# A change to a kernel

A Trainium2 kernel in raw Bass. Each change is traced through the code before it is run; then its result is given, and at the end why.

## The inputs

The reference program's inputs, by name, type and shape:

~~~text
x: float32 [1024, 128]
src: int32 [32768]
dst: int32 [32768]
edge_attr_64: float32 [32768, 64]
L0_gnn_mW1: float32 [320, 256]
L0_gnn_mb1: float32 [256]
L0_gnn_mW2: float32 [256, 256]
L0_gnn_mb2: float32 [256]
L0_gnn_mW3: float32 [256, 128]
L0_gnn_mb3: float32 [128]
L0_gnn_uW1: float32 [384, 256]
L0_gnn_ub1: float32 [256]
L0_gnn_uW2: float32 [256, 256]
L0_gnn_ub2: float32 [256]
L0_gnn_uW3: float32 [256, 128]
L0_gnn_ub3: float32 [128]
L1_gnn_W: float32 [128, 128]
L1_gnn_b: float32 [128]
~~~

## The kernel

This version passes the check below. Parts that the changes do not touch are left out, as marked.

~~~python
from contextlib import ExitStack
import concourse.bass as bass
from concourse import mybir
P = 128
ALU = mybir.AluOpType
ACT = mybir.ActivationFunctionType
F32 = mybir.dt.float32
F32R = mybir.dt.float32r
BF16 = mybir.dt.bfloat16
F16 = mybir.dt.float16
I32 = mybir.dt.int32
AX_X = mybir.AxisListType.X
LN_EPS = 1e-5
def gnn_preln_kernel(nc, x, src_cols, dst_cols, edge_attr_t, mW1, mb1, mW2, mb2_cols, mW3, mb3,
                     uW1, ub1_cols, uW2, ub2_cols, uW3, ub3, gcn_W, gcn_b, out):
    N, D = x.shape
    TILES = src_cols.shape[1]
    ED = edge_attr_t.shape[0]
    H = mW2.shape[0]
    NC = N // P
    KH = H // P
    GT = 4
    GE = GT * P
    GROUPS = TILES // GT
    HB = 512
    NH = N // HB
    HC = NC // NH
    halves_by_m = [(n, m) for n in range(NH) for m in range(KH)]
    VT = 10
    NW = 32
    WD = N // NW
    WK = WD * NC
    KR, KN, KP = 3, 86, 88
    MORE = NW * TILES
    WARM = 12
    PAD = 2 * VT
    HOT = 2
    PAIR_ATT = 32
    DR, DN, DP = 3, 342, 344
    IN_ROWS = (0, 2)
    assert D == P and 2 * ED == P and H == 2 * P and GROUPS % 2 == 0
    table_a = nc.dram_tensor("table_a", [N, H], F32).ap()
    table_b = nc.dram_tensor("table_b", [N, H], F32).ap()
    with ExitStack() as ctx:
        def sb(name, shape, dt=F32):
            return ctx.enter_context(nc.sbuf_tensor(name, shape, dt))
        def sem(name):
            return ctx.enter_context(nc.semaphore(name))
        bank = [ctx.enter_context(nc.psum_tensor(f"bank{i}", [P, HB], F32)) for i in range(8)]
# ... lines 50 to 54 left out
        u1_bank = [bank[2:4], bank[4:6]]
        u2_bank = [bank[6:8], bank[0:2]]
        u3_bank = bank[2:4]
        h2t_bank = bank[4:6]
        xw_bank = bank[6:8]
        agg_bank = bank[0:4]
        x_sb = sb("x_sb", [P, NC, D])
        ends_i = sb("ends_i", [P, 2, TILES], I32)
        src_i, dst_i = ends_i[:, 0, :], ends_i[:, 1, :]
# ... lines 64 to 76 left out
        gw_sb = sb("gw_sb", [P, D])
        gb_all = sb("gb_all", [P, D])
        iota_h = sb("iota_h", [P, DR * DN], F16)
        ident = sb("ident", [P, P])
        ones_col = sb("ones_col", [P, 1])
        w2_hi = sb("w2_hi", [P, KH, H], F32R)
# ... lines 83 to 87 left out
        mv = sb("mv", [P, NC, 2])
        root = sb("root", [P, 2, NC])
        inv_root = sb("inv_root", [P, 2, NC])
        rstd, dinv = inv_root[:, 0, :], inv_root[:, 1, :]
        h_sb = sb("h_sb", [P, NC, D])
# ... lines 93 to 113 left out
        rows_i = sb("rows_i", [1, 2 * NW], I32)
# ... lines 115 to 122 left out
        ct_sb = sb("ct_sb", [P, NC, N])
# ... lines 124 to 128 left out
        deg_in = sb("deg_in", [P, NC])
        cnt = sb("cnt", [P, NC])
        cb3 = sb("cb3", [P, NC, D])
        e_raw = sb("e_raw", [P, 2, GE])
        h1_hi = sb("h1_hi", [P, 2, KH, GE], F32R)
        h1_lo = sb("h1_lo", [P, 2, KH, GE], F32R)
        h2_sb = sb("h2_sb", [P, KH, GE])
        m_hi = sb("m_hi", [P, 2, GT, D], F32R)
        m_lo = sb("m_lo", [P, 2, GT, D], F32R)
        inc = sb("inc", [P, GT, DR * DN], F32R)
        dist = sb("dist", [P, GT, DR * DP], F16)
        h_hi, h_lo = inc[:, 2, 0:N], inc[:, 3, 0:N]
        w1_hi, w1_lo = inc[:, 1, 0:2 * H], inc[:, 1, 2 * H:4 * H]
        iota_f = ct_sb[:, 0, :]
        xb_sb = x_sb
        h_t = cb3[:, :, :].rearrange("p c d -> p (c d)")
        tab_all = tab_sb[:, :, :, :].rearrange("p c t n -> p (c t n)")
        got = tab_all.rearrange("p (b t s n) -> p b t s n", b=2, t=GT, s=2)
        u_a = tab_all[:, 0:KH * N].rearrange("p (k n) -> p k n", k=KH)
        sum_t = tab_all[:, KH * N:KH * N + N]
        x1_sb = tab_all[:, KH * N + N:KH * N + 2 * N].rearrange("p (c d) -> p c d", c=NC)
        tail_sb = oh_key[:, :, :, :, :].rearrange("p h t r n -> p (h t r n)").bitcast(F32)
        y_sb = tail_sb[:, 0:N].rearrange("p (c d) -> p c d", c=NC)
        o_sb = tail_sb[:, N:2 * N].rearrange("p (c d) -> p c d", c=NC)
        ld_x = [sem("ld_x0"), sem("ld_x1")]
        ld_idx = sem("ld_idx")
        ld_w1 = sem("ld_w1")
# ... lines 156 to 163 left out
        h_ready = sem("h_ready")
# ... lines 165 to 194 left out
        into_ready = sem("into_ready")
# ... lines 196 to 205 left out
        z2_psum = sem("z2_psum")
# ... lines 207 to 215 left out
        u1_added = sem("u1_added")
# ... lines 217 to 221 left out
        var2_ready = sem("var2_ready")
        std2_ready = sem("std2_ready")
        h2n_ready = sem("h2n_ready")
        h2t_psum = sem("h2t_psum")
        h2t_ready = sem("h2t_ready")
        xw_psum = sem("xw_psum")
        y_ready = sem("y_ready")
        agg_psum = sem("agg_psum")
        pre_ready = sem("pre_ready")
        gelu_ready = sem("gelu_ready")
        out_ready = sem("out_ready")
        stored = sem("stored")
        block = ctx.enter_context(nc.Block())
        def exists(g):
            return not isinstance(g, int) or 0 <= g < GROUPS
        def wait(engine, semaphore, value):
            if not isinstance(value, int) or value > 0:
                engine.wait_ge(semaphore, value)
        LAST_W = 2 * (NW - 1)
        def made_in(i):
            return 0 <= i and i + 1 < NW
        def summed_in(b, i):
            return b == 0 and 0 <= i < NW
        FIRST = -2
        def is_first(g):
            return isinstance(g, int) and g == 0
        def run_groups(engine, group, start, after=None):
            for g in range(start, GROUPS + 1):
                group(g, g % 2, g // 2)
                if after and g in after:
                    after[g]()
        @block.sync
        def _(sp):
            for n in range(NH):
                sp.dma_start(x_sb[:, n * HC:(n + 1) * HC, :],
                             x[n * HB:(n + 1) * HB, :].rearrange("(c p) d -> p c d", p=P)).then_inc(ld_x[n], 16)
            sp.dma_start(w1_sb[:, :, :], mW1[0:2 * D, :].rearrange("(k p) n -> p k n", p=P)).then_inc(ld_w1, 16)
            sp.dma_start(u1_sb[:, :, :], uW1.rearrange("(k p) n -> p k n", p=P)).then_inc(ld_u, 16)
            sp.dma_start(w2_sb[:, :, :], mW2.rearrange("(k p) n -> p k n", p=P)).then_inc(ld_u, 16)
            sp.dma_start(dst_i, dst_cols).then_inc(ld_idx, 16)
            sp.dma_start(src_i, src_cols).then_inc(ld_idx, 16)
            sp.dma_start(b1_all[:, :], mb1.partition_broadcast(P)).then_inc(ld_b1, 16)
            loads = [
                (w1e_sb[0:ED, :], mW1[2 * D:2 * D + ED, :]),
                (w1e_sb[ED:P, :], mW1[2 * D:2 * D + ED, :]),
                (ub1_sb[:, :], ub1_cols),
                (b2_sb[:, :], mb2_cols),
                (w3_sb[:, :, :], mW3.rearrange("(k p) n -> p k n", p=P)),
                (b3_all[:, :], mb3.partition_broadcast(P)),
                (u2_sb[:, :, :], uW2.rearrange("(k p) n -> p k n", p=P)),
                (ub2_sb[:, :], ub2_cols),
                (u3_sb[:, :, :], uW3.rearrange("(k p) n -> p k n", p=P)),
                (ub3_all[:, :], ub3.partition_broadcast(P)),
                (gw_sb[:, :], gcn_W),
                (gb_all[:, :], gcn_b.partition_broadcast(P)),
            ]
            for to, frm in loads:
                sp.dma_start(to, frm).then_inc(ld_w, 16)
            def load_edges(g, b):
                cols = edge_attr_t[:, bass.ds(g * GE, GE)]
                sp.dma_start(e_raw[0:ED, b, :], cols).then_inc(e_loaded[b], 16)
                sp.dma_start(e_raw[ED:P, b, :], cols).then_inc(e_loaded[b], 16)
            load_edges(0, 0)
            load_edges(1, 1)
            for pair in range(NC // 2):
                sp.wait_ge(tab_a_ready, pair + 1)
                rows = slice(2 * pair * P, 2 * (pair + 1) * P)
                sp.dma_start(table_a[rows, :].rearrange("(c p) n -> p c n", p=P),
                             tab_sb[:, 2 * pair:2 * pair + 2, 0, :]).then_inc(tab_a_stored, 16)
            for pair in range(NC // 2):
                sp.wait_ge(tab_b_ready, pair + 1)
                rows = slice(2 * pair * P, 2 * (pair + 1) * P)
                sp.dma_start(table_b[rows, :].rearrange("(c p) n -> p c n", p=P),
                             tab_sb[:, 2 * pair:2 * pair + 2, 1, :]).then_inc(tab_b_stored, 16)
            for i in range(GROUPS // 2 - 1):
                for b in range(2):
                    sp.wait_ge(z1t_psum, KH * (2 * i + b) + KH)
                    load_edges(2 * i + b + 2, b)
            for pair in range(NC // 2):
                sp.wait_ge(out_ready, pair + 1)
                rows = slice(2 * pair * P, 2 * (pair + 1) * P)
                sp.dma_start(out[rows, :].rearrange("(c p) d -> p c d", p=P),
                             o_sb[:, 2 * pair:2 * pair + 2, :]).then_inc(stored, 16)
            sp.wait_ge(stored, 16 * NC // 2)
        @block.gpsimd
        def _(pool):
            steps = [0]
            def step(ins):
                steps[0] += 1
                ins.then_inc(pool_step, 1)
                pool.wait_ge(pool_step, steps[0])
# ... lines 313 to 342 left out
            def gather_a(g, t):
                b, tile = g % 2, g * GT + t
                nc.gpsimd.indirect_dma_start(
                    got[:, b, t, 0, :], None, table_a,
                    bass.IndirectOffsetOnAxis(ap=ends_i[:, 0, tile:tile + 1], axis=0),
                ).then_inc(ga_done[b][t], 16)
            def gather_b(g, t):
                b, tile = g % 2, g * GT + t
                nc.gpsimd.indirect_dma_start(
                    got[:, b, t, 1, :], None, table_b,
                    bass.IndirectOffsetOnAxis(ap=ends_i[:, 1, tile:tile + 1], axis=0),
                ).then_inc(gb_done[b][t], 16)
            for t in range(GT):
                gather_a(0, t)
            pool.wait_ge(tab_b_stored, 16 * NC // 2)
            for t in range(GT):
                gather_b(0, t)
            for g in range(1, GROUPS):
                if g >= 2:
                    pool.wait_ge(z1t_psum, KH * (g - 1))
                for t in range(GT):
                    gather_a(g, t)
                    gather_b(g, t)
            pool.wait_ge(ld_w, 16 * 12)
            nc.gpsimd.tensor_tensor(xb_sb[:, :, :], x_sb[:, :, :],
                                    ub3_all[:, :].unsqueeze(1).broadcast_to([P, NC, D]), ALU.add).then_inc(xb_ready, 1)
        @block.tensor
        def _(pe):
            pe.wait_ge(consts_pool, 7)
            def turn_ends():
                pe.wait_ge(ends_ready, 1)
                for half in range(2):
                    mm = nc.tensor.transpose(bank[6][:, half * P:(half + 1) * P], dst_f[:, half * P:(half + 1) * P], ident[:, :])
                mm.then_inc(ends_turned, 1)
# ... lines 377 to 385 left out
            def turn_starts():
                pe.wait_ge(lo_ready, 1)
                nc.tensor.matmul(bank[6][0:1, 0:NW], lo_c[:, :], ident[0:NW, 0:NW], start=True, stop=True,
                                 skip_group_check=True)
                nc.tensor.matmul(bank[6][0:1, NW:2 * NW], more_c[:, :], upto[:, :], start=False, stop=True,
                                 skip_group_check=True).then_inc(lo_psum, 1)
            def keep_busy(times):
                for _ in range(times):
                    nc.tensor.matmul(bank[5][:, 0:P], ident[:, :], ident[:, :], start=True, stop=True)
# ... lines 395 to 488 left out
            def window(w):
                pe.wait_ge(w_hot, 2 * w + 2)
                wait(pe, w_out, w)
                for j in range(VT):
                    mm = nc.tensor.matmul(bank[2][:, 0:KR * KN], oh_low[:, w % HOT, j, :], oh_key[:, w % HOT, j, :, 0:KN],
                                          start=(j == 0), stop=(j == VT - 1), skip_group_check=True)
                mm.then_inc(w_psum, 1)
            def more_windows():
                pe.wait_ge(w_out, NW)
                visits = pe.value_load(rows_i[0:1, 2 * NW - 1:2 * NW], min_val=1, max_val=MORE)
                with pe.Fori(0, visits) as v:
                    pe.wait_ge(more_hot, v + 1)
                    nc.tensor.matmul(bank[2][:, 0:KR * KN], oh_low[:, 0, 0, :], oh_key[:, 0, 0, :, 0:KN],
                                     start=True, stop=True, skip_group_check=True).then_inc(more_psum, 1)
            def count_ends():
                pe.wait_ge(into_ready, 1)
                for c in range(NC):
                    mm = nc.tensor.matmul(bank[2][:, HB // 2 + HC * 4 + c:HB // 2 + HC * 4 + c + 1], into_part[:, c * P:(c + 1) * P], ones_col[:, :],
                                          start=(c == 0), stop=True, skip_group_check=True)
                mm.then_inc(into_psum, 1)
            def add_bias_of_sums():
                pe.wait_ge(cb3_ready, 1)
                for c in range(NC):
                    mm = nc.tensor.matmul(acc_bank[c // 4][:, (c % 4) * P:(c % 4 + 1) * P], cb3[:, c, :], ident[:, :],
                                          start=False, stop=(c % 4 == 3), skip_group_check=True)
                    if c % 4 == 3:
                        mm.then_inc(sums_ready, 1)
            def group(g, b, i):
                now, nxt, past = exists(g), exists(g + 1), exists(g - 1)
                if now:
                    second_layer(g, b, 0)
                    second_layer(g, b, 1)
                if g == LAST_W + 1:
                    more_windows()
                if nxt:
                    first_layer(g + 1, 1 - b, i + b, 0)
                if past:
                    scatter(g - 1, 1 - b, 0)
                if nxt:
                    first_layer(g + 1, 1 - b, i + b, 1)
                if now:
                    messages(g)
                if g == LAST_W + 1:
                    count_ends()
                if summed_in(b, i):
                    window(i)
                if past:
                    scatter(g - 1, 1 - b, 1)
                    scatter(g - 1, 1 - b, 2)
                    scatter(g - 1, 1 - b, 3)
# ... lines 539 to 545 left out
            for n, m in halves_by_m:
                if m == 0:
                    pe.wait_ge(sum_ready[n], 1)
                nc.tensor.matmul(u1_bank[n][m][:, :], u1_sb[:, 1, m * P:(m + 1) * P], sum_t[:, n * HB:(n + 1) * HB],
                                 start=True, stop=True).then_inc(u1_psum, 1)
            def update_second(n, m):
                if m == 0:
                    pe.wait_ge(u1_ready, KH * (n + 1))
                for kk in range(KH):
                    mm = nc.tensor.matmul(u2_bank[n][m][:, :], u2_sb[:, kk, m * P:(m + 1) * P],
                                          uh_sb[:, kk, n * HB:(n + 1) * HB], start=(kk == 0), stop=(kk == KH - 1))
                mm.then_inc(u2_psum, 1)
            def update_third(n):
                pe.wait_ge(u2_ready, KH * (n + 1))
                for c in range(n * HC, (n + 1) * HC):
                    for kk in range(KH):
                        mm = nc.tensor.matmul(u3_bank[n][:, (c % HC) * D:(c % HC + 1) * D],
                                              u_a[:, kk, c * P:(c + 1) * P], u3_sb[:, kk, :],
                                              start=(kk == 0 and c % HC == 0), stop=(kk == KH - 1), skip_group_check=True)
                mm.then_inc(u3_psum, 1)
# ... lines 566 to 568 left out
            update_third(0)
            update_second(1, 1)
            update_third(1)
            def turn_h(n):
                pe.wait_ge(h2n_ready, n + 1)
                for c in range(n * HC, (n + 1) * HC):
                    mm = nc.tensor.transpose(h2t_bank[n][:, (c % HC) * P:(c % HC + 1) * P], h_sb[:, c, :], ident[:, :])
                mm.then_inc(h2t_psum, 1)
            def times_w(n):
                pe.wait_ge(h2t_ready, n + 1)
                for c in range(n * HC, (n + 1) * HC):
                    mm = nc.tensor.matmul(xw_bank[n][:, (c % HC) * D:(c % HC + 1) * D], h_t[:, c * P:(c + 1) * P],
                                          gw_sb[:, :], start=(c % HC == 0), stop=True, skip_group_check=True)
                mm.then_inc(xw_psum, 1)
            def aggregate(n, chunks):
                pe.wait_ge(y_ready, n + 1)
                for c in chunks:
                    for s in range(n * HC, (n + 1) * HC):
                        mm = nc.tensor.matmul(agg_bank[c // 2][:, (c % 2) * D:(c % 2 + 1) * D],
                                              ct_sb[:, s, c * P:(c + 1) * P], y_sb[:, s, :],
                                              start=(s == 0 and c % 2 == 0), stop=(s == NC - 1), skip_group_check=True)
                    if n == NH - 1:
                        mm.then_inc(agg_psum, 1)
            turn_h(0)
            times_w(0)
            aggregate(0, range(2))
            turn_h(1)
            aggregate(0, range(2, NC - 2))
            times_w(1)
            aggregate(0, range(NC - 2, NC))
            aggregate(1, range(NC))
        @block.scalar
        def _(act):
            for n in range(NH):
                half, cols = slice(n * HC, (n + 1) * HC), slice(n * H, (n + 1) * H)
                act.wait_ge(var_ready, n + 1)
                nc.scalar.activation(root[:, 0, half], root[:, 0, half], ACT.Sqrt).then_inc(std_ready, 1)
                if n == 0:
                    act.wait_ge(ld_w1, 16)
                nc.scalar.copy(w1_hi[:, cols], w1_sb[:, n, :]).then_inc(w_hi_ready, 1)
            act.wait_ge(ld_u, 32)
            nc.scalar.activation(u_node[:, 1, :], u1_sb[:, 2, :], ACT.Copy, scale=-1.0).then_inc(u_node_ready, 1)
            nc.scalar.copy(w2_hi[:, :, :], w2_sb[:, :, :]).then_inc(w_hi_ready, 1)
            for n in range(NH):
                act.wait_ge(ht_psum, n + 1)
                nc.scalar.activation(h_hi[:, n * HB:(n + 1) * HB], bank[n][:, :], ACT.Relu).then_inc(h_hi_ready, 1)
            for pair in range(NC // 2):
                act.wait_ge(tab_psum, pair + 1)
                nc.scalar.copy(tab_sb[:, 2 * pair:2 * pair + 2, 0, :],
                               tab_bank[pair][:, :].rearrange("p (c n) -> p c n", c=2)).then_inc(tab_a_ready, 1)
            def relu_first(g, b, k):
                act.wait_ge(z1t_psum, KH * g + k + 1)
                wait(act, z2_psum, 2 * g - 2)
                nc.scalar.activation(h1_hi[:, b, k, :], z1t_bank[k][:, :], ACT.Relu).then_inc(h1_hi_ready, 1)
            def relu_second(g, m):
                act.wait_ge(z2_psum, 2 * g + m + 1)
                wait(act, m_psum, g)
                nc.scalar.activation(h2_sb[:, m, :], z2_bank[m][:, :], ACT.Relu, bias=b2_sb[:, m:m + 1]).then_inc(h2_ready, 1)
            def distance(g, t):
                wait(act, inc_ready, GT * g + (t - 3))
                to, of = dist[:, t, 0:N], iota_h[:, 0:N]
                if t in IN_ROWS:
                    to = dist[:, t, :].rearrange("p (r n) -> p r n", r=DR)[:, :, 0:DN]
                    of = iota_h[:, :].rearrange("p (r n) -> p r n", r=DR)
                nc.scalar.activation(to, of, ACT.Abs,
                                     bias=neg_mid[:, bass.ds(g * GT + t, 1)]).then_inc(dist_ready, 1)
            def high_messages(g, b):
                act.wait_ge(m_psum, g + 1)
                wait(act, scattered, GT * (g - 1))
                nc.scalar.copy(m_hi[:, b, :, :].rearrange("p t d -> p (t d)"), msg_bank[:, :]).then_inc(m_hi_ready, 1)
            def group(g, b, i):
                now, nxt, past = exists(g), exists(g + 1), exists(g - 1)
                if now:
                    relu_second(g, 0)
                if past:
                    distance(g - 1, 2)
                if now:
                    relu_second(g, 1)
                if nxt:
                    relu_first(g + 1, 1 - b, 0)
                if past:
                    distance(g - 1, 3)
                if nxt:
                    relu_first(g + 1, 1 - b, 1)
                if now:
                    distance(g, 0)
                    high_messages(g, b)
                    distance(g, 1)
                if summed_in(b, i):
                    window_out(i)
            def window_out(w):
                act.wait_ge(w_psum, w + 1)
                nc.scalar.copy(ct_sb[:, :, bass.ds(w * WD, WD)],
                               bank[2][:, 0:WK].rearrange("p (d a) -> p a d", a=NC)).then_inc(w_out, 1)
            act.wait_ge(ld_w, 16 * 12)
            for k in range(KH * NH):
                m, n = k // NH, k % NH
                act.wait_ge(uh_psum, k + 1)
                nc.scalar.activation(uh_sb[:, m, n * HB:(n + 1) * HB], bank[k % 2][:, :], ACT.Identity,
                                     bias=ub1_sb[:, m:m + 1]).then_inc(uh_ready, 1)
            act.wait_ge(mids_ready, 1)
            run_groups(act, group, FIRST + 1)
            act.wait_ge(sums_ready, 1)
            nc.scalar.copy(sum_t[:, 0:HB], acc_bank[0][:, :]).then_inc(sum_ready[0], 1)
            for k, (n, m) in enumerate(halves_by_m):
                act.wait_ge(u1_added, k + 1)
                nc.scalar.activation(uh_sb[:, m, n * HB:(n + 1) * HB], uh_sb[:, m, n * HB:(n + 1) * HB],
                                     ACT.Relu).then_inc(u1_ready, 1)
            for k, (n, m) in enumerate(halves_by_m):
                act.wait_ge(u2_psum, k + 1)
                nc.scalar.activation(u_a[:, m, n * HB:(n + 1) * HB], u2_bank[n][m][:, :], ACT.Relu,
                                     bias=ub2_sb[:, m:m + 1]).then_inc(u2_ready, 1)
            for n in range(NH):
                half = slice(n * HC, (n + 1) * HC)
                act.wait_ge(var2_ready, n + 1)
                nc.scalar.activation(root[:, :, half], root[:, :, half], ACT.Sqrt).then_inc(std2_ready, 1)
                act.wait_ge(h2t_psum, n + 1)
                nc.scalar.activation(h_t[:, n * HB:(n + 1) * HB], h2t_bank[n][:, :], ACT.Relu).then_inc(h2t_ready, 1)
            for pair in range(NC // 2):
                part = slice(2 * pair, 2 * pair + 2)
                act.wait_ge(pre_ready, pair + 1)
                nc.scalar.activation(o_sb[:, part, :], o_sb[:, part, :], ACT.Gelu).then_inc(gelu_ready, 1)
        @block.vector
        def _(dve):
            steps = [0]
            def step(ins):
                steps[0] += 1
                ins.then_inc(dve_step, 1)
            def settle():
                dve.wait_ge(dve_step, steps[0])
            def row_stats(rows, chunks, ready):
                for c in chunks:
                    step(nc.vector.bn_stats(stats[:, c, :], rows[:, c, :]))
                settle()
                for c in chunks:
                    step(nc.vector.bn_aggr(mv[:, c, :], stats[:, c, :]))
                settle()
                part = slice(chunks[0], chunks[-1] + 1)
                nc.vector.tensor_scalar(root[:, 0, part], mv[:, part, 1], LN_EPS, None, ALU.add).then_inc(ready, 1)
            def normalise(rows, chunks, roots, final):
                part = slice(chunks[0], chunks[-1] + 1)
                step(nc.vector.reciprocal(inv_root[:, 0:roots, part], root[:, 0:roots, part]))
                settle()
                for c in chunks:
                    hh = nc.vector.tensor_scalar(h_sb[:, c, :], rows[:, c, :], mv[:, c, 0:1], rstd[:, c:c + 1],
                                                 ALU.subtract, ALU.mult)
                hh.then_inc(final, 1)
            dve.wait_ge(consts_pool, 7)
            step(nc.vector.tensor_copy(iota_h[:, 0:N], iota_f[:, :]))
# ... lines 718 to 720 left out
                row_stats(x_sb, range(n * HC, (n + 1) * HC), var_ready)
            for n in range(NH):
                dve.wait_ge(std_ready, n + 1)
                normalise(x_sb, range(n * HC, (n + 1) * HC), 1, h_ready)
            for n in range(NH):
                part = slice(n * HB, (n + 1) * HB)
                dve.wait_ge(h_hi_ready, n + 1)
                nc.vector.scalar_tensor_tensor(h_lo[:, part], bank[n][:, :], 0.0, h_hi[:, part].bitcast(F32),
                                               ALU.max, ALU.subtract).then_inc(h_lo_ready, 1)
            dve.wait_ge(u_node_ready, 2)
            nc.vector.tensor_copy(u_node_hi[:, :, :], u_node[:, :, :]).then_inc(u_hi_ready, 1)
# ... lines 732 to 747 left out
            step(nc.vector.tensor_reduce(end_mm[:, :, 0], turned, AX_X, ALU.min))
            nc.vector.tensor_reduce(end_mm[:, :, 1], turned, AX_X, ALU.max).then_inc(end_mm_ready, 1)
            dve.wait_ge(ld_b1, 16)
            for pair in range(NC // 2):
# ... lines 752 to 755 left out
            def low_first(g, b, k):
                dve.wait_ge(h1_hi_ready, KH * g + k + 1)
                nc.vector.scalar_tensor_tensor(h1_lo[:, b, k, :], z1t_bank[k][:, :], 0.0,
                                               h1_hi[:, b, k, :].bitcast(F32), ALU.max,
                                               ALU.subtract).then_inc(h1_lo_ready, 1)
            def low_messages(g, b):
                dve.wait_ge(m_hi_ready, g + 1)
                nc.vector.tensor_tensor(m_lo[:, b, :, :].rearrange("p t d -> p (t d)"), msg_bank[:, :],
                                        m_hi[:, b, :, :].rearrange("p t d -> p (t d)").bitcast(F32),
                                        ALU.subtract).then_inc(m_lo_ready, 1)
# ... lines 766 to 775 left out
            def group(g, b, i):
                now, nxt, past = exists(g), exists(g + 1), exists(g - 1)
                makes = made_in(i)
                if makes:
                    tile0 = window_tile(i + 1)
                    one_hots(i + 1, tile0, b, (0, 1))
                if past:
                    incidence(g - 1, 1)
                if nxt:
                    add_pairs(g + 1, 1 - b, i + b)
                if makes:
                    one_hots(i + 1, tile0, b, (2,))
                if past:
                    incidence(g - 1, 2)
                if nxt:
                    low_first(g + 1, 1 - b, 0)
                if past:
                    incidence(g - 1, 3)
                if makes:
                    one_hots(i + 1, tile0, b, (3,))
                if nxt:
                    low_first(g + 1, 1 - b, 1)
                if makes:
                    one_hots(i + 1, tile0, b, (4,))
                if now:
                    incidence(g, 0)
                    low_messages(g, b)
                if summed_in(b, i):
                    window_sums(i)
            def add_pairs(g, b, n):
                for half in range(2):
                    tiles = slice(2 * half, 2 * half + 2)
                    for t in (2 * half, 2 * half + 1):
                        dve.wait_ge(ga_done[b][t], 16 * (n + 1))
                        dve.wait_ge(gb_done[b][t], 16 * (n + 1))
                    nc.vector.tensor_tensor(got[:, b, tiles, 0, :], got[:, b, tiles, 0, :], got[:, b, tiles, 1, :],
                                            ALU.add).then_inc(pair_added, 1)
            def window_tile(w):
                return dve.value_load(rows_i[0:1, bass.ds(w, 1)], min_val=0, max_val=TILES - 1)
            def one_hot(slot, j, tile, base):
                nc.vector.tensor_scalar(oh_low[:, slot, j, :], iota_h[:, 0:P], low_f[:, bass.ds(tile, 1)], None, ALU.is_equal)
                return nc.vector.tensor_scalar(oh_key[:, slot, j, :, 0:KN],
                                               iota_h[:, 0:KR * KN].rearrange("p (r n) -> p r n", r=KR), key_f[:, bass.ds(tile, 1)], base,
                                               ALU.subtract, ALU.is_equal)
            def one_hots(w, tile0, half, tiles):
                if tiles[0] == 0:
                    wait(dve, w_psum, w - 1)
                base = minus_base[:, bass.ds(w, 1)]
                for t in tiles:
                    j = half * (VT // 2) + t
                    hot = one_hot(w % HOT, j, tile0 + j, base)
                    if t == VT // 2 - 1:
                        hot.then_inc(w_hot, 1)
            def window_sums(w):
                dve.wait_ge(w_out, w + 1)
                counts = ct_sb[:, :, bass.ds(w * WD, WD)]
                nc.vector.tensor_reduce(into_part[:, bass.ds(w * WD, WD)], counts.rearrange("p a d -> p d a"),
                                        AX_X, ALU.add)
                nc.vector.tensor_reduce(from_part[:, bass.ds(w, 1), :].rearrange("p w a -> p (w a)"), counts,
                                        AX_X, ALU.add).then_inc(w_sums, 1)
            def more_windows():
# ... lines 837 to 840 left out
                def then(ins):
                    done[0] += 1
                    ins.then_inc(more_step, 1)
                STEPS = 15
                counts = bank[2][:, 0:WK]
                visits = dve.value_load(rows_i[0:1, 2 * NW - 1:2 * NW], min_val=1, max_val=MORE)
                with dve.Fori(0, visits) as v:
# ... lines 848 to 863 left out
                    tile = dve.value_load(more_i[0:1, 1:2], min_val=0, max_val=TILES + VT)
                    one_hot(0, 0, tile, minus_base[:, bass.ds(w, 1)]).then_inc(more_hot, 1)
                    dve.wait_ge(more_psum, v + 1)
                    then(nc.vector.tensor_reduce(add_into[:, :], counts.rearrange("p (d a) -> p d a", a=NC),
# ... lines 868 to 878 left out
                assert done[0] == STEPS
                nc.vector.tensor_reduce(deg_out[:, :], from_part[:, :, :].rearrange("p w a -> p a w"),
                                        AX_X, ALU.add).then_inc(into_ready, 1)
            def degrees():
                dve.wait_ge(into_psum, 1)
                step(nc.vector.tensor_copy(deg_in[:, :], bank[2][:, HB // 2 + HC * 4:HB // 2 + HC * 4 + NC]))
                settle()
                step(nc.vector.tensor_scalar(root[:, 1, :], deg_in[:, :], 1.0, None, ALU.add))
                dve.wait_ge(into_ready, 1)
                step(nc.vector.tensor_tensor(cnt[:, :], deg_in[:, :], deg_out[:, :], ALU.add))
                settle()
                nc.vector.tensor_tensor(cb3[:, :, :], b3_all[:, :].unsqueeze(1).broadcast_to([P, NC, D]),
                                        cnt[:, :].unsqueeze(2).broadcast_to([P, NC, D]), ALU.mult).then_inc(cb3_ready, 1)
            dve.wait_ge(end_mm_psum, 1)
            first, last = bank[7][0:NW, 0:TILES], bank[7][0:NW, TILES:2 * TILES]
# ... lines 894 to 914 left out
            settle()
            nc.vector.tensor_tensor(more_c[:, :], more_c[:, :], ident[0:NW, NW - 1:NW], ALU.add).then_inc(lo_ready, 1)
            def middles():
                step(nc.vector.tensor_tensor(neg_mid[:, :], src_f[:, 0:TILES], dst_f[:, 0:TILES], ALU.add))
# ... lines 919 to 926 left out
                settle()
                nc.vector.tensor_tensor(half_gap[:, :], half_gap[:, :], part_f[:, :], ALU.max).then_inc(mids_ready, 1)
                dve.wait_ge(mids_ready, 1)
            middles()
            dve.wait_ge(lo_psum, 1)
            step(nc.vector.tensor_copy(rows_f[:, :, :].rearrange("p a w -> p (a w)"), bank[6][0:1, 0:2 * NW]))
            settle()
            nc.vector.tensor_copy(rows_i[:, :], rows_f[:, :, :].rearrange("p a w -> p (a w)")).then_inc(rows_ready, 1)
            dve.wait_ge(rows_ready, 1)
            tile0 = window_tile(0)
            for half in range(2):
                one_hots(0, tile0, half, range(VT // 2))
            run_groups(dve, group, FIRST + 1, {LAST_W: more_windows, LAST_W + 1: degrees})
            dve.wait_ge(sums_ready, 2)
            nc.vector.tensor_copy(sum_t[:, HB:N], acc_bank[1][:, :]).then_inc(sum_ready[1], 1)
            for k, (n, m) in enumerate(halves_by_m):
                dve.wait_ge(u1_psum, k + 1)
                nc.vector.tensor_tensor(uh_sb[:, m, n * HB:(n + 1) * HB], u1_bank[n][m][:, :],
                                        uh_sb[:, m, n * HB:(n + 1) * HB], ALU.add).then_inc(u1_added, 1)
            chunks_of = [range(n * HC, (n + 1) * HC) for n in range(NH)]
            def residual(n):
                half = slice(n * HC, (n + 1) * HC)
                dve.wait_ge(u3_psum, n + 1)
                step(nc.vector.tensor_tensor(x1_sb[:, half, :].rearrange("p c d -> p (c d)"), u3_bank[n][:, :],
                                             xb_sb[:, half, :].rearrange("p c d -> p (c d)"), ALU.add))
            dve.wait_ge(xb_ready, 1)
            def scaled_by_root(n):
                dve.wait_ge(xw_psum, n + 1)
                for c in chunks_of[n]:
                    yy = nc.vector.tensor_scalar(y_sb[:, c, :], xw_bank[n][:, (c % HC) * D:(c % HC + 1) * D],
                                                 dinv[:, c:c + 1], None, ALU.mult)
                yy.then_inc(y_ready, 1)
            for n in range(NH):
                residual(n)
                settle()
                row_stats(x1_sb, chunks_of[n], var2_ready)
                if n == NH - 1:
                    scaled_by_root(0)
                dve.wait_ge(std2_ready, n + 1)
                normalise(x1_sb, chunks_of[n], 2, h2n_ready)
            scaled_by_root(NH - 1)
            dve.wait_ge(y_ready, NH)
            for c in range(NC):
                step(nc.vector.scalar_tensor_tensor(o_sb[:, c, :], y_sb[:, c, :], dinv[:, c:c + 1], gb_all[:, :],
                                                    ALU.mult, ALU.add))
            settle()
            def before_gelu(pair):
                dve.wait_ge(agg_psum, 2 * (pair + 1))
                for c in (2 * pair, 2 * pair + 1):
                    pre = nc.vector.scalar_tensor_tensor(o_sb[:, c, :], agg_bank[pair][:, (c % 2) * D:(c % 2 + 1) * D],
                                                         dinv[:, c:c + 1], o_sb[:, c, :], ALU.mult, ALU.add)
                pre.then_inc(pre_ready, 1)
            def after_gelu(pair):
                part = slice(2 * pair, 2 * pair + 2)
                dve.wait_ge(gelu_ready, pair + 1)
                nc.vector.tensor_tensor(o_sb[:, part, :], o_sb[:, part, :], x1_sb[:, part, :],
                                        ALU.add).then_inc(out_ready, 1)
# ... lines 984 to 988 left out
def kernel(**inputs):
# ... lines 990 to 994 left out
    def columns(v, n):
        return np.ascontiguousarray(v.reshape(-1, n).T)
    def row(v):
        return np.ascontiguousarray(v.reshape(1, -1))
    L = "L0_gnn_"
# ... lines 1000 to 1014 left out
    args = [nc.dram_tensor(k, list(v.shape), mybir.dt.from_np(v.dtype), kind="ExternalInput").ap()
            for k, v in arrays.items()]
    out = nc.dram_tensor("out", list(a["x"].shape), F32, kind="ExternalOutput").ap()
# ... lines 1018 to 1021 left out
~~~

## The check

Each version is built for the chip and then run in the instruction-level simulator with its race detector on. The run must end, and the outputs must be finite and agree with the reference within bounds. A version can fail by a data race, a semaphore race, a deadlock, NaN or inf, wrong values, a read of memory that it has not written, or a refusal by the build. The simulator fills memory that was never written with NaN and refuses most reads of bytes that still belong to an earlier tile. The race detector takes semaphore waits and drains, with what follows from them, as order. Queue order serves between TensorE's matmuls and transposes, except in the row-tile case below; on another engine it does not order a compute instruction's write after an earlier compute instruction's read, whatever the distance. It also counts as data races, when nothing orders them, two engines on one PSUM bank and 32-partition quadrant, reads included; two matmuls from different row tiles of one tiling mode into one bank and quadrant; and two Pool instructions in which different Q7 cores both read or both write the same 16 partitions, the cores being counted from each operand's start partition. A wait on an engine's compute instruction covers its earlier compute instructions. Most reads of SBUF or PSUM bytes last written under another tensor's name are refused, padding included.

## Change 1, to the kernel above

~~~diff
--- before.py
+++ after.py
@@ -34,6 +34,9 @@
     MORE = NW * TILES
     WARM = 12
     PAD = 2 * VT
+    CAP = 4096
+    MOST = (MORE * P + VT * P + CAP) // CAP + 1
+    PIECES = NC * NC
     HOT = 2
     PAIR_ATT = 32
     DR, DN, DP = 3, 342, 344
@@ -55,9 +58,8 @@
         u1_bank = [bank[2:4], bank[4:6]]
         u2_bank = [bank[6:8], bank[0:2]]
         u3_bank = bank[2:4]
-        h2t_bank = bank[4:6]
+        agg_bank = bank[4:6]
         xw_bank = bank[6:8]
-        agg_bank = bank[0:4]
         x_sb = sb("x_sb", [P, NC, D])
         ends_i = sb("ends_i", [P, 2, TILES], I32)
         src_i, dst_i = ends_i[:, 0, :], ends_i[:, 1, :]
@@ -129,27 +131,34 @@
         deg_in = sb("deg_in", [P, NC])
         cnt = sb("cnt", [P, NC])
         cb3 = sb("cb3", [P, NC, D])
+        passes_f = sb("passes_f", [1, 2])
+        passes_i = sb("passes_i", [1, 3], I32)
+        zero_r = sb("zero_r", [1, P], F32R)
+        marks = sb("marks", [1, 2])
+        scale_h = sb("scale_h", [P, NC])
         e_raw = sb("e_raw", [P, 2, GE])
-        h1_hi = sb("h1_hi", [P, 2, KH, GE], F32R)
-        h1_lo = sb("h1_lo", [P, 2, KH, GE], F32R)
+        ring = sb("ring", [P, GT * DR * DN + 4 * KH * GE], F32R)
         h2_sb = sb("h2_sb", [P, KH, GE])
         m_hi = sb("m_hi", [P, 2, GT, D], F32R)
         m_lo = sb("m_lo", [P, 2, GT, D], F32R)
-        inc = sb("inc", [P, GT, DR * DN], F32R)
         dist = sb("dist", [P, GT, DR * DP], F16)
+        inc = ring[:, 0:GT * DR * DN].rearrange("p (t n) -> p t n", t=GT)
+        h1_hi, h1_lo = [ring[:, GT * DR * DN + k * 2 * KH * GE:GT * DR * DN + (k + 1) * 2 * KH * GE].rearrange(
+            "p (b k e) -> p b k e", b=2, k=KH) for k in range(2)]
+        ct_r = ring[:, GT * DR * DN - GT * N:GT * DR * DN + 4 * KH * GE]
+        ct_all = ct_sb[:, :, :].rearrange("p c n -> p (c n)")
         h_hi, h_lo = inc[:, 2, 0:N], inc[:, 3, 0:N]
         w1_hi, w1_lo = inc[:, 1, 0:2 * H], inc[:, 1, 2 * H:4 * H]
         iota_f = ct_sb[:, 0, :]
         xb_sb = x_sb
-        h_t = cb3[:, :, :].rearrange("p c d -> p (c d)")
+        agg_sb = cb3[:, :, :].rearrange("p c d -> p (c d)")
         tab_all = tab_sb[:, :, :, :].rearrange("p c t n -> p (c t n)")
         got = tab_all.rearrange("p (b t s n) -> p b t s n", b=2, t=GT, s=2)
         u_a = tab_all[:, 0:KH * N].rearrange("p (k n) -> p k n", k=KH)
         sum_t = tab_all[:, KH * N:KH * N + N]
         x1_sb = tab_all[:, KH * N + N:KH * N + 2 * N].rearrange("p (c d) -> p c d", c=NC)
         tail_sb = oh_key[:, :, :, :, :].rearrange("p h t r n -> p (h t r n)").bitcast(F32)
-        y_sb = tail_sb[:, 0:N].rearrange("p (c d) -> p c d", c=NC)
-        o_sb = tail_sb[:, N:2 * N].rearrange("p (c d) -> p c d", c=NC)
+        o_sb = tail_sb[:, 0:N].rearrange("p (c d) -> p c d", c=NC)
         ld_x = [sem("ld_x0"), sem("ld_x1")]
         ld_idx = sem("ld_idx")
         ld_w1 = sem("ld_w1")
@@ -222,11 +231,16 @@
         var2_ready = sem("var2_ready")
         std2_ready = sem("std2_ready")
         h2n_ready = sem("h2n_ready")
-        h2t_psum = sem("h2t_psum")
-        h2t_ready = sem("h2t_ready")
+        passes_ready = sem("passes_ready")
+        zero_ready = sem("zero_ready")
+        self_added = sem("self_added")
+        ct_pass = sem("ct_pass")
+        agg_pass = sem("agg_pass")
+        part_mark = sem("part_mark")
+        h_part_hi = sem("h_part_hi")
+        h_part_lo = sem("h_part_lo")
+        agg_ready = sem("agg_ready")
         xw_psum = sem("xw_psum")
-        y_ready = sem("y_ready")
-        agg_psum = sem("agg_psum")
         pre_ready = sem("pre_ready")
         gelu_ready = sem("gelu_ready")
         out_ready = sem("out_ready")
@@ -366,6 +380,26 @@
             pool.wait_ge(ld_w, 16 * 12)
             nc.gpsimd.tensor_tensor(xb_sb[:, :, :], x_sb[:, :, :],
                                     ub3_all[:, :].unsqueeze(1).broadcast_to([P, NC, D]), ALU.add).then_inc(xb_ready, 1)
+            pool.wait_ge(into_ready, 1)
+            diagonal = ct_all[:, 0:(NC - 1) * (N + P)].rearrange("p (s n) -> p s n", n=N + P)[:, :, 0:P]
+            nc.gpsimd.tensor_tensor(diagonal, diagonal, ident[:, :].unsqueeze(1).broadcast_to([P, NC - 1, P]), ALU.add)
+            diagonal = ct_all[:, (NC - 1) * (N + P):NC * N]
+            nc.gpsimd.tensor_tensor(diagonal, diagonal, ident[:, :], ALU.add).then_inc(self_added, 1)
+            pool.wait_ge(ct_pass, 1)
+            pool.wait_ge(passes_ready, 1)
+            again = pool.value_load(passes_i[0:1, 1:2], min_val=1, max_val=MOST)
+            pieces = pool.value_load(passes_i[0:1, 2:3], min_val=1, max_val=PIECES)
+            with pool.Fori(0, again) as v:
+                pool.wait_ge(agg_pass, v + 2)
+                with pool.Fori(0, pieces) as u:
+                    part = ct_all[:, bass.ds(u * P, P)]
+                    nc.gpsimd.tensor_scalar(part, part, -float(CAP), 0.0, ALU.add, ALU.max)
+                nc.gpsimd.memset(marks[:, 0:1], 0.0).then_inc(part_mark, 1)
+                pool.wait_ge(part_mark, v + 1)
+                with pool.Fori(0, pieces) as u:
+                    part = bass.ds(u * P, P)
+                    nc.gpsimd.tensor_scalar(ct_r[:, part], ct_all[:, part], float(CAP), None, ALU.min)
+                nc.gpsimd.memset(marks[:, 1:2], 0.0).then_inc(ct_pass, 1)
         @block.tensor
         def _(pe):
             pe.wait_ge(consts_pool, 7)
@@ -510,7 +544,7 @@
                 pe.wait_ge(cb3_ready, 1)
                 for c in range(NC):
                     mm = nc.tensor.matmul(acc_bank[c // 4][:, (c % 4) * P:(c % 4 + 1) * P], cb3[:, c, :], ident[:, :],
-                                          start=False, stop=(c % 4 == 3), skip_group_check=True)
+                                          start=False, stop=(c % 4 == 3), is_transpose=True, skip_group_check=True)
                     if c % 4 == 3:
                         mm.then_inc(sums_ready, 1)
             def group(g, b, i):
@@ -569,34 +603,34 @@
             update_third(0)
             update_second(1, 1)
             update_third(1)
-            def turn_h(n):
-                pe.wait_ge(h2n_ready, n + 1)
+            def times_w(n):
+                pe.wait_ge(agg_ready, n + 1)
                 for c in range(n * HC, (n + 1) * HC):
-                    mm = nc.tensor.transpose(h2t_bank[n][:, (c % HC) * P:(c % HC + 1) * P], h_sb[:, c, :], ident[:, :])
-                mm.then_inc(h2t_psum, 1)
-            def times_w(n):
-                pe.wait_ge(h2t_ready, n + 1)
-                for c in range(n * HC, (n + 1) * HC):
-                    mm = nc.tensor.matmul(xw_bank[n][:, (c % HC) * D:(c % HC + 1) * D], h_t[:, c * P:(c + 1) * P],
+                    mm = nc.tensor.matmul(xw_bank[n][:, (c % HC) * D:(c % HC + 1) * D], agg_sb[:, c * P:(c + 1) * P],
                                           gw_sb[:, :], start=(c % HC == 0), stop=True, skip_group_check=True)
-                mm.then_inc(xw_psum, 1)
-            def aggregate(n, chunks):
-                pe.wait_ge(y_ready, n + 1)
-                for c in chunks:
-                    for s in range(n * HC, (n + 1) * HC):
-                        mm = nc.tensor.matmul(agg_bank[c // 2][:, (c % 2) * D:(c % 2 + 1) * D],
-                                              ct_sb[:, s, c * P:(c + 1) * P], y_sb[:, s, :],
-                                              start=(s == 0 and c % 2 == 0), stop=(s == NC - 1), skip_group_check=True)
-                    if n == NH - 1:
-                        mm.then_inc(agg_psum, 1)
-            turn_h(0)
+                    if c % 2:
+                        mm.then_inc(xw_psum, 1)
+            pe.wait_ge(u1_added, KH * NH)
+            pe.wait_ge(zero_ready, 1)
+            for n in range(NH):
+                mm = nc.tensor.matmul(agg_bank[n][:, :], zero_r[:, :], w2_hi[0:1, :, :].rearrange("p k n -> p (k n)"),
+                                      start=True, stop=False, skip_group_check=True)
+            mm.then_inc(agg_pass, 1)
+            pe.wait_ge(passes_ready, 1)
+            passes = pe.value_load(passes_i[0:1, 0:1], min_val=1, max_val=MOST)
+            with pe.Fori(0, passes) as v:
+                pe.wait_ge(ct_pass, v + 1)
+                for half in range(NH):
+                    for part, ready in ((m_hi, h_part_hi), (m_lo, h_part_lo)):
+                        pe.wait_ge(ready, half + 1)
+                        for s in range(HC):
+                            for n in range(NH):
+                                col = (half * HC + s) * N + n * HB
+                                mm = nc.tensor.matmul(agg_bank[n][:, :], part[:, half, s, :], ct_r[:, col:col + HB],
+                                                      start=False, stop=False, skip_group_check=True)
+                mm.then_inc(agg_pass, 1)
             times_w(0)
-            aggregate(0, range(2))
-            turn_h(1)
-            aggregate(0, range(2, NC - 2))
             times_w(1)
-            aggregate(0, range(NC - 2, NC))
-            aggregate(1, range(NC))
         @block.scalar
         def _(act):
             for n in range(NH):
@@ -682,8 +716,13 @@
                 half = slice(n * HC, (n + 1) * HC)
                 act.wait_ge(var2_ready, n + 1)
                 nc.scalar.activation(root[:, :, half], root[:, :, half], ACT.Sqrt).then_inc(std2_ready, 1)
-                act.wait_ge(h2t_psum, n + 1)
-                nc.scalar.activation(h_t[:, n * HB:(n + 1) * HB], h2t_bank[n][:, :], ACT.Relu).then_inc(h2t_ready, 1)
+                act.wait_ge(h2n_ready, n + 1)
+                nc.scalar.activation(m_hi[:, n, :, :], h_sb[:, half, :], ACT.Relu).then_inc(h_part_hi, 1)
+            act.wait_ge(passes_ready, 1)
+            passes = act.value_load(passes_i[0:1, 0:1], min_val=1, max_val=MOST)
+            act.wait_ge(agg_pass, passes + 1)
+            for n in range(NH):
+                nc.scalar.copy(agg_sb[:, n * HB:(n + 1) * HB], agg_bank[n][:, :]).then_inc(agg_ready, 1)
             for pair in range(NC // 2):
                 part = slice(2 * pair, 2 * pair + 2)
                 act.wait_ge(pre_ready, pair + 1)
@@ -705,9 +744,9 @@
                 settle()
                 part = slice(chunks[0], chunks[-1] + 1)
                 nc.vector.tensor_scalar(root[:, 0, part], mv[:, part, 1], LN_EPS, None, ALU.add).then_inc(ready, 1)
-            def normalise(rows, chunks, roots, final):
+            def normalise(rows, chunks, final):
                 part = slice(chunks[0], chunks[-1] + 1)
-                step(nc.vector.reciprocal(inv_root[:, 0:roots, part], root[:, 0:roots, part]))
+                step(nc.vector.reciprocal(inv_root[:, 0, part], root[:, 0, part]))
                 settle()
                 for c in chunks:
                     hh = nc.vector.tensor_scalar(h_sb[:, c, :], rows[:, c, :], mv[:, c, 0:1], rstd[:, c:c + 1],
@@ -721,7 +760,7 @@
                 row_stats(x_sb, range(n * HC, (n + 1) * HC), var_ready)
             for n in range(NH):
                 dve.wait_ge(std_ready, n + 1)
-                normalise(x_sb, range(n * HC, (n + 1) * HC), 1, h_ready)
+                normalise(x_sb, range(n * HC, (n + 1) * HC), h_ready)
             for n in range(NH):
                 part = slice(n * HB, (n + 1) * HB)
                 dve.wait_ge(h_hi_ready, n + 1)
@@ -879,6 +918,22 @@
                 assert done[0] == STEPS
                 nc.vector.tensor_reduce(deg_out[:, :], from_part[:, :, :].rearrange("p w a -> p a w"),
                                         AX_X, ALU.add).then_inc(into_ready, 1)
+            def count_passes():
+                step(nc.vector.tensor_scalar(passes_f[:, 0:1], rows_i[:, 2 * NW - 1:2 * NW], float(P),
+                                             float(VT * P + CAP), ALU.mult, ALU.add))
+                settle()
+                step(nc.vector.tensor_copy(passes_i[:, 1:2], passes_f[:, 0:1]))
+                settle()
+                step(nc.vector.tensor_scalar(passes_i[:, 0:1], passes_i[:, 1:2], 12, None, ALU.arith_shift_right))
+                settle()
+                step(nc.vector.tensor_copy(passes_f[:, 0:1], passes_i[:, 0:1]))
+                settle()
+                step(nc.vector.tensor_scalar(passes_i[:, 1:2], passes_f[:, 0:1], -1.0, 1.0, ALU.add, ALU.max))
+                step(nc.vector.tensor_scalar(passes_f[:, 1:2], passes_f[:, 0:1], float(PIECES - 1),
+                                             -float(PIECES - 2), ALU.mult, ALU.add))
+                settle()
+                nc.vector.tensor_scalar(passes_i[:, 2:3], passes_f[:, 1:2], float(PIECES), None,
+                                        ALU.min).then_inc(passes_ready, 1)
             def degrees():
                 dve.wait_ge(into_psum, 1)
                 step(nc.vector.tensor_copy(deg_in[:, :], bank[2][:, HB // 2 + HC * 4:HB // 2 + HC * 4 + NC]))
@@ -936,13 +991,22 @@
             tile0 = window_tile(0)
             for half in range(2):
                 one_hots(0, tile0, half, range(VT // 2))
-            run_groups(dve, group, FIRST + 1, {LAST_W: more_windows, LAST_W + 1: degrees})
+            run_groups(dve, group, FIRST + 1, {1: count_passes, LAST_W: more_windows, LAST_W + 1: degrees})
+            def cap_counts(chunks):
+                for c in chunks:
+                    capped = nc.vector.tensor_scalar(ct_r[:, c * N:(c + 1) * N], ct_sb[:, c, :], float(CAP), None, ALU.min)
+                return capped
+            dve.wait_ge(self_added, 1)
+            dve.wait_ge(z2_psum, KH * GROUPS)
+            cap_counts(range(HC, NC))
+            nc.vector.tensor_scalar(zero_r[:, :], iota_h[0:1, 0:P], 0.0, None, ALU.mult).then_inc(zero_ready, 1)
             dve.wait_ge(sums_ready, 2)
             nc.vector.tensor_copy(sum_t[:, HB:N], acc_bank[1][:, :]).then_inc(sum_ready[1], 1)
             for k, (n, m) in enumerate(halves_by_m):
                 dve.wait_ge(u1_psum, k + 1)
                 nc.vector.tensor_tensor(uh_sb[:, m, n * HB:(n + 1) * HB], u1_bank[n][m][:, :],
                                         uh_sb[:, m, n * HB:(n + 1) * HB], ALU.add).then_inc(u1_added, 1)
+            cap_counts(range(HC)).then_inc(ct_pass, 1)
             chunks_of = [range(n * HC, (n + 1) * HC) for n in range(NH)]
             def residual(n):
                 half = slice(n * HC, (n + 1) * HC)
@@ -950,31 +1014,33 @@
                 step(nc.vector.tensor_tensor(x1_sb[:, half, :].rearrange("p c d -> p (c d)"), u3_bank[n][:, :],
                                              xb_sb[:, half, :].rearrange("p c d -> p (c d)"), ALU.add))
             dve.wait_ge(xb_ready, 1)
-            def scaled_by_root(n):
-                dve.wait_ge(xw_psum, n + 1)
+            def low_part(n):
+                half = slice(n * HC, (n + 1) * HC)
+                dve.wait_ge(h_part_hi, n + 1)
+                nc.vector.scalar_tensor_tensor(m_lo[:, n, :, :], h_sb[:, half, :], 0.0, m_hi[:, n, :, :].bitcast(F32),
+                                               ALU.max, ALU.subtract).then_inc(h_part_lo, 1)
+            for n in range(NH):
+                half = slice(n * HC, (n + 1) * HC)
+                residual(n)
+                settle()
+                row_stats(x1_sb, chunks_of[n], var2_ready)
+                if n:
+                    low_part(n - 1)
+                dve.wait_ge(std2_ready, n + 1)
+                step(nc.vector.reciprocal(inv_root[:, :, half], root[:, :, half]))
+                settle()
+                step(nc.vector.tensor_tensor(scale_h[:, half], rstd[:, half], dinv[:, half], ALU.mult))
+                settle()
                 for c in chunks_of[n]:
-                    yy = nc.vector.tensor_scalar(y_sb[:, c, :], xw_bank[n][:, (c % HC) * D:(c % HC + 1) * D],
-                                                 dinv[:, c:c + 1], None, ALU.mult)
-                yy.then_inc(y_ready, 1)
-            for n in range(NH):
-                residual(n)
-                settle()
-                row_stats(x1_sb, chunks_of[n], var2_ready)
-                if n == NH - 1:
-                    scaled_by_root(0)
-                dve.wait_ge(std2_ready, n + 1)
-                normalise(x1_sb, chunks_of[n], 2, h2n_ready)
-            scaled_by_root(NH - 1)
-            dve.wait_ge(y_ready, NH)
-            for c in range(NC):
-                step(nc.vector.scalar_tensor_tensor(o_sb[:, c, :], y_sb[:, c, :], dinv[:, c:c + 1], gb_all[:, :],
-                                                    ALU.mult, ALU.add))
-            settle()
+                    hh = nc.vector.tensor_scalar(h_sb[:, c, :], x1_sb[:, c, :], mv[:, c, 0:1], scale_h[:, c:c + 1],
+                                                 ALU.subtract, ALU.mult)
+                hh.then_inc(h2n_ready, 1)
+            low_part(NH - 1)
             def before_gelu(pair):
-                dve.wait_ge(agg_psum, 2 * (pair + 1))
+                dve.wait_ge(xw_psum, pair + 1)
                 for c in (2 * pair, 2 * pair + 1):
-                    pre = nc.vector.scalar_tensor_tensor(o_sb[:, c, :], agg_bank[pair][:, (c % 2) * D:(c % 2 + 1) * D],
-                                                         dinv[:, c:c + 1], o_sb[:, c, :], ALU.mult, ALU.add)
+                    pre = nc.vector.scalar_tensor_tensor(o_sb[:, c, :], xw_bank[c // HC][:, (c % HC) * D:(c % HC + 1) * D],
+                                                         dinv[:, c:c + 1], gb_all[:, :], ALU.mult, ALU.add)
                 pre.then_inc(pre_ready, 1)
             def after_gelu(pair):
                 part = slice(2 * pair, 2 * pair + 2)
~~~

### Trace

1. The diff, in order.
 - Constants `CAP`, `MOST`, `PIECES`.
 - `agg_bank` moves from `bank[0:4]` to `bank[4:6]`; `h2t_bank` goes; `xw_bank` stays `bank[6:8]`.
 - New `passes_f`, `passes_i`, `zero_r`, `marks`, `scale_h`. `inc`, `h1_hi`, `h1_lo` become views of `ring`, with `ct_r` over them. `agg_sb` views `cb3`; `y_sb` goes; `o_sb` moves to `tail_sb[:, 0:N]`.
 - Semaphores replaced.
 - Pool: diagonal add, then a capping loop.
 - PE: `is_transpose=True` in `add_bias_of_sums`; zero matmuls, a pass loop, `times_w` last, `xw_psum` on odd `c`.
 - ACT: high parts into `m_hi`, then copies of `agg_bank`.
 - DVE: `count_passes`, `cap_counts`, `low_part`, `scale_h`; `before_gelu` reads `xw_bank`.

2. Sizes of the views. H = 256, KH = 2, GE = 512. `inc` needs 4*3*342 = 4104 elements and `h1_hi` plus `h1_lo` need 4*2*512 = 4096, so `ring` has 8200. `ct_r` is `ring[8:8200]`, 8192 elements, which is NC*N for N = 1024. Its columns 4096 onward start at ring 4104, exactly where `h1_hi` starts. All of it has one tensor name. The new tensors add under 1 KiB per partition, so the growth is small.

3. Can `cap_counts(range(HC, NC))` overwrite live `h1` data? It waits `z2_psum, KH * GROUPS`, the last second-layer count that `relu_second` also expects. PE has then consumed the h1 parts, and the DVE's own reads in `low_first` precede `h1_lo_ready`. The second call writes the `inc` half after `dve.wait_ge(sums_ready, 2)`, whose increment follows every scatter on the PE queue. The ordering closes as far as printed; `second_layer` and `scatter` are left out.

4. Does the diagonal land correctly? The first slice covers 7*(1024+128) = 8064 columns, seven blocks at s*1152, that is chunk s, column s*128. The last is 8064:8192, chunk 7, column 896. Pool waits `into_ready`, issued after the DVE's sums over `ct_sb`, which themselves follow `w_out`. Degrees therefore do not see the added identity, and `self_added` precedes the capping. Both Pool operands start at partition 0, so no two cores share a group.

5. `count_passes`, run after group 1. The passing code needs windows up to group 62, consistent with TILES = 256, so `MORE` = 8192. For visits = 1: 128+1280+4096 = 5504, shifted by 12, gives 1 pass; `again` = 1; pieces = 63-62 = 1. For 2 passes: `again` = 1, pieces = min(64, 64). At most 1053952 >> 12 = 257, below `MOST` = 258. Each dependent instruction has a `settle()` between.

6. Can the pass loop hang? The zero matmuls set `agg_pass` = 1. The DVE raises `ct_pass` to 1, pass 0 raises `agg_pass` to 2, and Pool's `agg_pass, v + 2` opens at v = 0. It raises `ct_pass` to 2, which pass 1 waits for. With p passes, the last finishes at `agg_pass` = p+1, which ACT awaits. With p = 1 Pool does one spare piece after PE has read `ct_r`; nobody reads it later. A middle trip v needs `agg_pass` = v+2 before touching `ct_r`. `part_mark` separates Pool's two inner loops. No cycle appears, and `ct_pass` increments are ordered through `agg_pass`.

7. Are bytes of `agg_bank` free at the zero matmul? `bank[4:6]` was last `u1_bank[1]`, read by the DVE up to `u1_added` = 4, and PE waits `u1_added, KH * NH`. `zero_r` is `iota_h` times 0, written before `zero_ready`; `w2_hi[0:1]` supplies 512 columns. Later matmuls use `start=False` and add onto zero.

8. The algebra. `scale_h` = rstd*dinv with dinv positive, so the relu commutes with the scale. `part[:, half, s, :]` as lhsT against `ct_r` gives [D, nodes], and `times_w` uses that as lhsT with `gw_sb`. Final dinv and bias follow. `m_hi` and `m_lo` are rewritten only after `u3_psum`, hence after the scatters. `low_part` waits `h_part_hi`, and PE waits for each part. This agrees with the old formula.

9. Does `is_transpose=True` with `start=False` still add onto the scatter sums? The Trainium skill's PSUM page says transposes of 1- or 2-byte elements never accumulate; for fp32 it does not say so. `cb3` is fp32. The effect stays uncertain and would appear only as values or a builder refusal.

10. The output end. `times_w(0)` issues c = 0, 1, 2, 3, all to `xw_bank[0]` = `bank[6]`, at columns 0, 128, 256, 384. The new lines are:
 `if c % 2:` / `mm.then_inc(xw_psum, 1)`.
 The increment at c = 1 makes `xw_psum` 1 while matmuls c = 2 and c = 3 are still to come on the same bank. The DVE has
 `dve.wait_ge(xw_psum, pair + 1)`,
 which for pair 0 is a wait for 1, and then reads `xw_bank[c // HC][:, ...]` for c = 0, 1: also `bank[6]`, all 128 partitions.

11. Does anything hold matmuls c = 2, 3 back until that read ends, or hold the read until they finish? PE waits only `agg_ready, n + 1` at the head of `times_w`, raised by ACT before any `xw_bank` read. The DVE's wait of 1 covers c = 0 and 1 only. Its prior waits (`std2_ready`, `h_part_hi`) precede the end of aggregation. The columns are disjoint, but the check counts one bank and quadrant as the conflict, and the Trainium skill's PSUM page measures collisions at disjoint columns too. The question ends in a fault: PE write against DVE read, unordered in all four quadrants.

12. Same shape for `times_w(1)`: c = 5 raises `xw_psum` to 3, pair 2 reads `bank[7]`, while c = 6, 7 write `bank[7]`. Pairs 1 and 3 are safe within their own banks, since they wait for 2 and 4. The removed arrangement had `agg_bank[c // 2]`, one bank per pair, so its pairwise signal did not expose a bank still being written. The caller of `before_gelu` is among omitted lines, but the diff leaves it alone and the wait inside is printed.

13. Remaining: `o_sb` in `tail_sb[:, 0:N]` is written after every window matmul, through `sums_ready`; each output DMA waits `out_ready`. `agg_sb` over `cb3` is written after PE's bias matmuls. Both close.

14. Ranking: the `bank[6]` pair in steps 10 and 11 lacks order on every schedule, so the detector should report it. The fp32 transpose accumulation is only a possible fault, of values or of the build. The forecast is a data race, a PSUM bank conflict between the `times_w` matmuls c = 2, 3 and the DVE read in `before_gelu(0)`.

Verdict before the run: it fails with a data race (chance of passing: 6 in 100).

### Result

The version failed with a data race.

~~~text
PsumBankConflict: PSUM bank conflict (core 0): DVE READ(bank6) and the earlier PE WRITE(bank6) both use PSUM bank 6, partitions 0-31, and nothing orders them: the earlier instruction is PE instruction #3462 and engine DVE is only synchronized with PE instructions through #3460.
Prior Instruction I-6482 :  PE Matmult out=[dt.float32@bank6_set+384:[[512, 128], [1, 128]]] in=[dt.float32@gw_sb_set:[[128, 128], [1, 128]], dt.float32@cb3_set+384:[[1024, 128], [1, 128]]] start_tensor_calc=False stop_tensor_calc=True tile_size=(128, 128) tile_position=(0, 0)  update:S[xw_psum]++1
Current Instruction I-14054 : DVE TensorScalarPtr wait:S[xw_psum]>=1 out=[dt.float32@oh_key_set:[[2640, 128], [1, 128]]] in=[dt.float32@bank6_set:[[512, 128], [1, 128]], dt.float32@inv_root_set+8:[[16, 128], [1, 1]], dt.float32@gb_all_set:[[128, 128], [1, 128]]] op0=AluOpType.mult reverse0=False op1=AluOpType.add reverse1=False apply_transpose=False is_tensor_scalar_addr=False is_scalar_tensor_tensor=True is_tensor_tensor_scan=False negate_second_output=False 
~~~

## Trying a fix

Steps 10 to 12 found this: the read at `xw_psum` >= 1 is covered through PE #3460, while #3462, the c = 3 matmul at `bank6_set+384`, still writes bank 6. The wait must cover a bank's last matmul: 2 for pairs 0 and 1, 4 for pairs 2 and 3.

~~~diff
--- before.py
+++ after.py
@@ -1038,5 +1038,5 @@
             low_part(NH - 1)
             def before_gelu(pair):
-                dve.wait_ge(xw_psum, pair + 1)
+                dve.wait_ge(xw_psum, 2 * (pair // 2) + 2)
                 for c in (2 * pair, 2 * pair + 1):
                     pre = nc.vector.scalar_tensor_tensor(o_sb[:, c, :], xw_bank[c // HC][:, (c % HC) * D:(c % HC + 1) * D],
~~~

Count 2 comes with c = 3 and count 4 with c = 7, the last writes to banks 6 and 7, so each read follows all writes to its bank. PE raises exactly four, so no wait starves, and `times_w` waits for nothing from `before_gelu`, so no cycle forms. The increments lie on one PE queue. The remaining risk is the fp32 accumulation with `is_transpose=True`, or a value error in the pass loop, which the race may have hidden. Chance of passing: 82 in 100.

The patched version passed the check.

The run confirms the patched wait: the race is gone, no second fault shows, and outputs pass in the simulator; the patched version was not run on a chip. The patch cures the fault and leaves the rest of the change in place. It gives up pair-level overlap: pair 0 now waits for c = 2 and 3, pair 2 for c = 6 and 7. Covering the bank's last matmul is one way to order the two engines, not the only one: the later matmuls on a bank could instead wait for the earlier pair's read. A bank per pair, set at `xw_bank = bank[6:8]` together with the indices and the `start` flags that go with it, is another place to mend.

## Why change 1 failed

The check counts a TensorE write and a VectorE read by bank and 32-partition quadrant, not by column, so disjoint columns do not help. Before the change `agg_bank[c // 2]` gave each pair its own bank, and the pair's signal followed the last write to it.

A chip is exposed too: the Trainium skill's PSUM page measured such accesses, disjoint columns included, as `PSUM_COLLISION` with mostly wrong read data. Whether these instructions overlap in time there was not run.

The trace in hindsight. The forecast was right. Steps 10 and 11 decided it, and they hold. Step 12's second site, pair 2 on `bank[7]`, follows by the same count; no message shows it, and the patched wait orders it too. Step 9's doubt about the fp32 `is_transpose=True` with `start=False` is settled for the check: the patched version keeps that line, the build did not refuse it, and the outputs agreed with the reference. Step 3 leaned partly on the left-out `second_layer` and `scatter`; step 5 inferred TILES = 256 from the group count, as `kernel` is partly left out.

To carry over. When a change makes per-pair signals guard results packed several pairs to a PSUM bank, check that each TensorE write to that bank and quadrant is ordered either before or after each read, whichever columns the two touch. A signal that covers only the columns the reader takes leaves the later writes unordered, unless they wait for the read.
